# A change to a kernel

A Trainium2 kernel in Tile for eight cores. Each change is traced through the code before it is run; then its result is given, and at the end why.

## The inputs

From the reference program:

~~~python
kernel_name = 'mk_adj_ffn_d2_adj_r2_dc3b48'
~~~

The reference program's inputs, by name, type and shape, before any split over the cores:

~~~text
x: bfloat16 [32, 256, 128]
adj: bfloat16 [32, 256, 256]
L0_gnn_W_rel: bfloat16 [128, 128]
L0_gnn_b_rel: bfloat16 [128]
L0_gnn_W_root: bfloat16 [128, 128]
L0_gnn_ln_gamma: bfloat16 [128]
L0_gnn_ln_beta: bfloat16 [128]
L0_ffn_Wr: bfloat16 [128, 8]
L0_ffn_br: bfloat16 [8]
L0_ffn_W1: bfloat16 [8, 128, 256]
L0_ffn_b1: bfloat16 [8, 256]
L0_ffn_W2: bfloat16 [8, 256, 128]
L0_ffn_b2: bfloat16 [8, 128]
L0_ffn_gamma: bfloat16 [128]
L0_ffn_beta: bfloat16 [128]
L1_gnn_W_t: bfloat16 [128, 128]
L1_gnn_b_t: bfloat16 [128]
L1_gnn_W_h: bfloat16 [128, 128]
L1_gnn_theta: bfloat16 [128, 128]
L1_ffn_router_w: bfloat16 [8, 128]
L1_ffn_w1: bfloat16 [8, 341, 128]
L1_ffn_w2: bfloat16 [8, 128, 341]
L1_ffn_w3: bfloat16 [8, 341, 128]
~~~

## The kernel

This version passes the check below.

~~~python
from contextlib import ExitStack
from concourse import bass, mybir
from concourse.masks import make_identity
from concourse.kernels.custom_comms.mesh import tile_mesh_allgather_device
ALL = [list(range(8))]
AF = mybir.ActivationFunctionType
OP = mybir.AluOpType
AX = mybir.AxisListType
F32 = mybir.dt.float32
BF = mybir.dt.bfloat16
U32 = mybir.dt.uint32
EPS = 1e-5
H = 341
HC = [(0, 128), (128, 128), (256, 85)]
BUFS = {"h": 4, "m": 2, "y": 1, "g": 1}
W3O, W2O, WTOT = 384, 768, 1152
def input_shard_spec():
    s = ("core_a", "core_b", "hbm")
    sh = (s, None, None)
    return {"x": sh, "adj": sh, "L1_ffn_w1": sh, "L1_ffn_w2": sh, "L1_ffn_w3": sh}
def kernel(tc, ins, outs):
    nc = tc.nc
    out = outs[0]
    V, S, T, G = nc.vector, nc.scalar, nc.tensor, nc.gpsimd
    with tc.sbuf_pool(name="cst", bufs=1) as cst, tc.sbuf_pool(name="wk", bufs=2) as wk, \
            tc.psum_pool(name="ps", bufs=2) as ps, \
            tc.tile_pool(name="dr", bufs=1, space=bass.MemoryType.DRAM) as dr, ExitStack() as ctx:
        def sb(shape, dt, name):
            return cst.tile(shape, dt, name=name)
        def pt_(name, tag="h"):
            return ps.tile([128, 4, 128], BF, name=name, tag=tag, bufs=BUFS[tag])
        def pp(name, tag, shape=(128, 4, 128), dt=F32):
            return ps.tile(list(shape), dt, name=name, tag=tag, bufs=BUFS[tag])
        def ph(name, shape=(128, 4, 128)):
            return pp(name, "h", shape)
        def pm(name, shape=(128, 4, 128)):
            return pp(name, "m", shape)
        def py(name, shape=(128, 4, 128)):
            return pp(name, "y", shape)
        act_order = ExitStack()
        act_order.enter_context(tc.manual_schedule(engines={mybir.EngineType.Activation}))
        S.preload_act_table_set("natural_log_exp_and_others")
        jz = sb([128, 256], BF, "jz")
        V.memset(jz[:], 0.0)
        jk = pp("jk", "g", (128, 256))
        def warm(k):
            for _ in range(k):
                tc.keep_in_program_order(T.matmul(jk[:], lhsT=jz[:, 0:128], rhs=jz[:], start=True, stop=True))
        warm(13)
        epsA = sb([128, 1], F32, "epsA")
        G.memset(epsA[:], EPS)
        epsB = sb([128, 1], F32, "epsB")
        G.memset(epsB[:], EPS * EPS)
        ones_r = sb([1, 128], BF, "ones_r")
        G.memset(ones_r[:], 1.0)
        mh = sb([128, 8], F32, "mh")
        G.memset(mh[:], -0.5)
        ones_c = sb([128, 1], BF, "ones_c")
        G.memset(ones_c[:], 1.0)
        m256 = sb([128, 128], F32, "m256")
        G.memset(m256[:], 1.0 / 256.0)
        ident = sb([128, 128], BF, "ident")
        make_identity(nc, ident[:])
        mine = sb([128, WTOT], BF, "mine")
        G.memset(mine[:], 0.0)
        wall = sb([128, 8, WTOT], BF, "wall")
        adjT = [sb([128, 2, 2, 256], BF, f"adjT{X}") for X in range(2)]
        adjN = [sb([128, 2, 2, 256], BF, f"adjN{X}") for X in range(2)]
        xb = [sb([128, 4, 128], BF, f"xb{X}") for X in range(2)]
        adj = [sb([128, 4, 256], BF, f"adj{X}") for X in range(2)]
        nc.sync.dma_start(out=xb[0][:].rearrange("p (b h) c -> p b (h c)", b=2), in_=ins["x"][0:2].rearrange("b (p h) c -> p b (h c)", h=2))
        brel = sb([1, 128], BF, "brel")
        nc.scalar.dma_start(out=brel[:], in_=ins["L0_gnn_b_rel"][:].unsqueeze(0))
        nc.scalar.dma_start(out=adj[0][:].rearrange("p (b h) c -> p b (h c)", b=2), in_=ins["adj"][0:2].rearrange("b (p h) c -> p b (h c)", h=2))
        nc.sync.dma_start(out=xb[1][:].rearrange("p (b h) c -> p b (h c)", b=2), in_=ins["x"][2:4].rearrange("b (p h) c -> p b (h c)", h=2))
        wrr = sb([128, 256], BF, "wrr")
        nc.scalar.dma_start(out=wrr[:, 0:128], in_=ins["L0_gnn_W_rel"][:, :])
        nc.scalar.dma_start(out=wrr[:, 128:256], in_=ins["L0_gnn_W_root"][:, :])
        def col(name, key):
            t0 = sb([128, 1], BF, name + "0")
            nc.sync.dma_start(out=t0[:], in_=ins[key][:].unsqueeze(1))
            t = sb([128, 1], F32, name)
            G.tensor_copy(t[:], t0[:])
            return t
        g_gam = col("g_gam", "L0_gnn_ln_gamma")
        g_bet = col("g_bet", "L0_gnn_ln_beta")
        nc.sync.dma_start(out=adj[1][:].rearrange("p (b h) c -> p b (h c)", b=2), in_=ins["adj"][2:4].rearrange("b (p h) c -> p b (h c)", h=2))
        def row(name, key, n):
            t = sb([1, n], BF, name)
            nc.sync.dma_start(out=t[:], in_=ins[key][:].unsqueeze(0))
            return t
        def full(name, key, shape, src=None):
            t = sb(shape, BF, name)
            nc.sync.dma_start(out=t[:], in_=src if src is not None else ins[key][:, :])
            return t
        w1n = sb([128, 3, 128], BF, "w1n")
        w3n = sb([128, 3, 128], BF, "w3n")
        for key, dst in (("L1_ffn_w1", w1n), ("L1_ffn_w3", w3n)):
            nc.sync.dma_start(out=dst[:, 0:2, :], in_=ins[key][0, 0:256, :].rearrange("(k p) c -> p k c", k=2))
            nc.sync.dma_start(out=dst[:85, 2, :], in_=ins[key][0, 256:341, :])
        w2n = full("w2n", "", [128, H], ins["L1_ffn_w2"][0])
        wr0 = full("wr0", "L0_ffn_Wr", [128, 8])
        br0 = full("br0", "", [128, 8], ins["L0_ffn_br"][:].unsqueeze(0).broadcast_to([128, 8]))
        W1 = full("W1", "", [128, 8, 256], ins["L0_ffn_W1"].rearrange("e d f -> d e f"))
        b1 = full("b1", "L0_ffn_b1", [8, 256])
        W2 = sb([128, 8, 2, 128], BF, "W2")
        nc.sync.dma_start(out=W2[:].rearrange("p e k d -> p (e k) d"), in_=ins["L0_ffn_W2"].rearrange("e (k p) d -> p (e k) d", p=128))
        b2 = full("b2", "L0_ffn_b2", [8, 128])
        fgam = full("fgam", "", [128, 128], ins["L0_ffn_gamma"][:].unsqueeze(0).broadcast_to([128, 128]))
        fbet = full("fbet", "", [128, 128], ins["L0_ffn_beta"][:].unsqueeze(0).broadcast_to([128, 128]))
        th0 = full("th0", "L1_gnn_theta", [128, 128])
        wh = full("wh", "L1_gnn_W_h", [128, 128])
        wt = full("wt", "L1_gnn_W_t", [128, 128])
        bt = row("bt", "L1_gnn_b_t", 128)
        rw = full("rw", "L1_ffn_router_w", [8, 128])
        def stats(src, nm, n=4):
            st = sb([128, n, 6], F32, nm + "st")
            mv = sb([128, n, 2], F32, nm + "mv")
            for i in range(n):
                V.bn_stats(st[:, i, :], src[:, i, :])
            for i in range(n):
                V.bn_aggr(mv[:, i, :], st[:, i, :])
            return mv
        def rstd_act(mv, nm):
            r = sb([128, 4], F32, nm + "r")
            S.activation(r[:], mv[:, :, 1], AF.Ln, bias=epsA[:])
            S.activation(r[:], r[:], AF.Exp, scale=-0.5)
            return r
        def rstd_pow(mv, nm):
            r = sb([128, 4], F32, nm + "r")
            V.tensor_scalar(r[:], mv[:, :, 1], EPS, None, OP.add)
            G.tensor_tensor(r[:], r[:], mh[:, 0:4], op=OP.pow)
            return r
        def exp_from_tanh(t, nm):
            den = sb(list(t.shape), F32, nm + "den")
            V.tensor_scalar(den[:], t[:], -1.0, 1.0, OP.mult, OP.add)
            V.reciprocal(den[:], den[:])
            V.scalar_tensor_tensor(t[:], t[:], 1.0, den[:], OP.add, OP.mult)
        def norm_dve(src, mv, r, nm):
            o = sb([128, 4, 128], BF, nm)
            for i in range(4):
                V.tensor_scalar(o[:, i, :], src[:, i, :], mv[:, i, 0:1], r[:, i:i + 1], OP.subtract, OP.mult)
            return o
        def norm_split(src, mv, r, nm):
            o = sb([128, 4, 128], BF, nm)
            nmr = sb([128, 4], F32, nm + "n")
            V.scalar_tensor_tensor(nmr[:], mv[:, :, 0], -1.0, r, OP.mult, OP.mult)
            for i in range(4):
                if i % 2:
                    S.activation(o[:, i, :], src[:, i, :], AF.Identity, bias=nmr[:, i:i + 1], scale=r[:, i:i + 1])
                else:
                    V.tensor_scalar(o[:, i, :], src[:, i, :], mv[:, i, 0:1], r[:, i:i + 1], OP.subtract, OP.mult)
            return o
        def transpose4(src, nm, tag="h"):
            p = pt_(nm + "p", tag)
            for i in range(4):
                T.transpose(p[:, i, :], src[:, i, :], ident[:])
            return p
        def fl(t):
            return t[:].rearrange("p a t -> p (a t)")
        def bias_mm(dst, rowv):
            T.matmul(dst[:].rearrange("p a t -> p (a t)"), lhsT=ones_r[:], rhs=rowv[:].unsqueeze(1).broadcast_to([1, 4, 128]), start=True, stop=False)
        x1, xlT = [None, None], [None, None]
        wrc = sb([128, 8], F32, "wrc")
        meanp = None
        def l0_gnn(X):
            mv = stats(xb[X], f"a{X}")
            rr = sb([128, 2, 4], F32, f"rr{X}")
            S.activation(rr[:, 0, :], mv[:, :, 1], AF.Ln, bias=epsA[:])
            S.activation(rr[:, 1, :], mv[:, :, 1], AF.Ln, bias=epsB[:], scale=1.0 + EPS)
            S.activation(rr[:], rr[:], AF.Exp, scale=-0.5)
            h0 = norm_dve(xb[X], mv, rr[:, 1, :], f"h0{X}")
            nb = sb([128, 4], F32, f"nb{X}")
            V.scalar_tensor_tensor(nb[:], mv[:, :, 0], -1.0, rr[:, 0, :], OP.mult, OP.mult)
            s1 = sb([128, 4], F32, f"sp{X}")
            V.tensor_scalar(s1[:], rr[:, 0, :], 1.0, None, OP.add)
            yield
            p = transpose4(h0, f"hT{X}", "m")
            hT = sb([128, 4, 128], BF, f"hT{X}")
            V.tensor_scalar(hT[:], p[:], g_gam[:], g_bet[:], OP.mult, OP.add)
            yield
            cv = cvs[X]
            hw = pm(f"hw{X}")
            for i in range(4):
                T.matmul(hw[:, i, :], lhsT=hT[:, i, :], rhs=wrr[:, 0:128], start=True, stop=True)
            hwr = sb([128, 4, 128], BF, f"hwr{X}")
            S.copy(hwr[:], hw[:])
            yield
            xx0 = sb([128, 4, 128], F32, f"xx0{X}")
            for i in range(4):
                G.tensor_scalar(xx0[:, i, :], xb[X][:, i, :], s1[:, i:i + 1], nb[:, i:i + 1], OP.mult, OP.add)
            for i in range(4):
                T.matmul(cv[:, i, :], lhsT=hT[:, i, :], rhs=wrr[:, 128:256], start=False, stop=False)
            for i in range(4):
                b, ih = divmod(i, 2)
                for jh in range(2):
                    T.matmul(cv[:, i, :], lhsT=adjT[X][:, b, jh, ih * 128:(ih + 1) * 128], rhs=hwr[:, 2 * b + jh, :], start=False, stop=(i == 3 and jh == 1))
            x1t = sb([128, 4, 128], F32, f"x1{X}")
            V.scalar_tensor_tensor(x1t[:], cv[:], 0.0, xx0[:], OP.max, OP.add)
            x1[X] = x1t
            yield
            mv = stats(x1t, f"b{X}")
            r1 = rstd_act(mv, f"b{X}")
            yield
            xl = norm_split(x1t, mv, r1[:], f"xl{X}")
            for b in range(2):
                for h in range(2):
                    T.matmul(meanp[:, 2 * X + b:2 * X + b + 1], lhsT=xl[:, 2 * b + h, :], rhs=ones_c[:], start=(h == 0), stop=(h == 1))
            yield
            p = transpose4(xl, f"xlT{X}", "m")
            t = sb([128, 4, 128], BF, f"xlT{X}")
            V.tensor_copy(t[:], p[:])
            xlT[X] = t
        def adj_T(X, b, tag):
            if True:
                p = pt_(f"at{X}{b}", tag)
                for jh in range(2):
                    for ih in range(2):
                        T.transpose(p[:].rearrange("p (j i) t -> p j i t", j=2)[:, jh, ih, :], adj[X][:, 2 * b + ih, jh::2], ident[:])
                S.copy(adjT[X][:, b], p[:].rearrange("p (j i) t -> p j (i t)", j=2))
        gens = [l0_gnn(X) for X in range(2)]
        def step(gs):
            for g in gs:
                next(g, None)
        step(gens)
        adj_T(0, 0, "h")
        adj_T(0, 1, "h")
        cvs = [ph(f"cv{X}") for X in range(2)]
        for X in range(2):
            bias_mm(cvs[X], brel)
        warm(6)
        step(gens[:1])
        adj_T(1, 0, "y")
        adj_T(1, 1, "y")
        step(gens[1:])
        step(gens)
        deg = py("deg", (128, 8))
        step(gens)
        warm(14)
        meanp = pp("meanp", "h", (128, 4))
        V.tensor_copy(wrc[:], wr0[:])
        step(gens)
        step(gens)
        for X in range(2):
            for b in range(2):
                for ih in range(2):
                    for jh in range(2):
                        T.matmul(deg[:, 4 * X + 2 * b + ih:4 * X + 2 * b + ih + 1], lhsT=adjT[X][:, b, jh, ih * 128:(ih + 1) * 128], rhs=ones_c[:],
                                 start=(jh == 0), stop=(jh == 1))
        degs = sb([128, 8], F32, "degs")
        V.tensor_scalar(degs[:], deg[:], 1e-6, None, OP.add)
        norm = sb([128, 8], F32, "norm")
        G.tensor_tensor(norm[:], degs[:], mh[:], op=OP.pow)
        dg = sb([128, 8, 128], BF, "dg")
        G.tensor_tensor(dg[:], ident[:].unsqueeze(1).broadcast_to([128, 8, 128]), norm[:].unsqueeze(2).broadcast_to([128, 8, 128]), op=OP.mult)
        th = sb([128, 128], BF, "th")
        G.tensor_scalar(th[:], th0[:], 0.5, None, OP.mult)
        whn = sb([128, 128], BF, "whn")
        G.tensor_scalar(whn[:], wh[:], -0.5, None, OP.mult)
        x1b = []
        for X in range(2):
            t = sb([128, 4, 128], F32, f"x1b{X}")
            G.tensor_tensor(t[:], x1[X][:], fbet[:].unsqueeze(1).broadcast_to([128, 4, 128]), op=OP.add)
            x1b.append(t)
        warm(4)
        prod = sb([128, 4, 8], F32, "prod")
        V.tensor_tensor(prod[:], meanp[:].unsqueeze(2).broadcast_to([128, 4, 8]), wrc[:].unsqueeze(1).broadcast_to([128, 4, 8]), op=OP.mult)
        lg = pm("lg", (128, 4, 8))
        T.matmul(lg[:].rearrange("p b e -> p (b e)"), lhsT=m256[:], rhs=prod[:].rearrange("p b e -> p (b e)"), start=True, stop=True)
        warm(6)
        lo = sb([128, 4, 8], F32, "lo")
        V.tensor_tensor(lo[:], lg[:], br0[:].unsqueeze(1).broadcast_to([128, 4, 8]), op=OP.add)
        m1 = sb([128, 4], F32, "m1")
        V.tensor_reduce(m1[:], lo[:], axis=AX.X, op=OP.max)
        V.tensor_tensor(lo[:], lo[:], m1[:].unsqueeze(2).broadcast_to([128, 4, 8]), op=OP.subtract)
        p1 = sb([128, 4, 8], F32, "p1")
        S.activation(p1[:], lo[:], AF.Exp)
        S.preload_act_table(AF.Gelu)
        s1 = sb([128, 4], F32, "s1r")
        V.tensor_reduce(s1[:], p1[:], axis=AX.X, op=OP.add)
        V.reciprocal(s1[:], s1[:])
        V.tensor_tensor(p1[:], p1[:], s1[:].unsqueeze(2).broadcast_to([128, 4, 8]), op=OP.mult)
        ld = sb([128, 8], F32, "ld")
        V.tensor_reduce(ld[:], p1[:].rearrange("p b e -> p e b"), axis=AX.X, op=OP.add)
        lds = sb([128, 8, 8], F32, "lds")
        tile_mesh_allgather_device(tc, lds[:], ld[:], "R p f -> S p R f", replica_groups=ALL)
        step(gens)
        for i, (n, o0) in enumerate(((w1n, 0), (w3n, W3O))):
            p = pp(f"pw{i}", "m", (128, 512), BF)
            for k, (o, m) in enumerate(HC):
                T.transpose(p[:, o:o + m], n[:m, k, :], ident[:m, :m])
            V.tensor_copy(mine[:, o0:o0 + H], p[:, :H])
        p = pp("pw2", "m", (128, 512), BF)
        for k, (o, m) in enumerate(HC):
            T.transpose(p[:m, k * 128:(k + 1) * 128], w2n[:, o:o + m], ident[:])
        V.tensor_copy(mine[:, W2O:W2O + 256], p[:, 0:256])
        V.tensor_copy(mine[:85, W2O + 256:W2O + 384], p[:85, 256:384])
        tile_mesh_allgather_device(tc, wall[:], mine[:], "R p f -> S p R f", replica_groups=ALL)
        rwp = ps.tile([128, 8], BF, name="rwp", tag="m", bufs=BUFS["m"])
        T.transpose(rwp[:], rw[:], ident[:8, :8])
        rwT = sb([128, 8], BF, "rwT")
        V.tensor_copy(rwT[:], rwp[:])
        for X in range(2):
            for b in range(2):
                p = ph(f"ant{X}{b}")
                for jh in range(2):
                    for ih in range(2):
                        T.matmul(p[:, 2 * jh + ih, :], lhsT=adj[X][:, 2 * b + ih, jh::2], rhs=dg[:, 4 * X + 2 * b + ih, :],
                                 start=(jh == 0 and ih == 0), stop=(jh == 1 and ih == 1))
                for jh in range(2):
                    c = 4 * X + 2 * b + jh
                    S.activation(adjN[X][:, b, jh], p[:].rearrange("p (j i) t -> p j (i t)", j=2)[:, jh], AF.Copy, scale=norm[:, c:c + 1])
        warm(22)
        sc = sb([128, 8], F32, "sc")
        V.tensor_reduce(sc[:], lds[:].rearrange("p r e -> p e r"), axis=AX.X, op=OP.add)
        V.reciprocal(sc[:], sc[:])
        V.tensor_scalar(sc[:], sc[:], 5.0, 1.0, OP.mult, OP.min)
        p2 = sb([128, 4, 8], F32, "p2")
        V.tensor_tensor(p2[:], p1[:], sc[:].unsqueeze(1).broadcast_to([128, 4, 8]), op=OP.mult)
        mx = sb([128, 4, 8], F32, "mx")
        ix = sb([128, 4, 8], U32, "ix")
        for b in range(4):
            V.max(mx[:, b, :], p2[:, b, :])
            V.max_index(ix[:, b, :], mx[:, b, :], p2[:, b, :])
        ixc = sb([1, 4, 2], U32, "ixc")
        V.tensor_copy(ixc[:], ix[0:1, :, 0:2])
        ixf = sb([8, 4, 2], F32, "ixf")
        V.tensor_copy(ixf[:], ix[0:8, :, 0:2])
        pidx = sb([8, 1], F32, "pidx")
        G.iota(pidx[:], pattern=[[0, 1]], base=0, channel_multiplier=1, allow_small_or_imprecise_dtypes=True)
        ohT = sb([8, 4, 2], F32, "ohT")
        V.tensor_scalar(ohT[:], ixf[:], pidx[:], None, OP.is_equal)
        ohTb = sb([8, 4, 2], BF, "ohTb")
        V.tensor_copy(ohTb[:], ohT[:])
        b1p = pm("b1p", (128, 2, 8))
        for k in range(2):
            T.matmul(b1p[:, k, :], lhsT=b1[:, k * 128:(k + 1) * 128], rhs=ohTb[:].rearrange("e b k -> e (b k)"), start=True, stop=True)
        _, regs = nc.values_load_multi_w_load_instructions(
            ixc[:].rearrange("p b k -> p (b k)"), engines=[mybir.EngineType.PE], min_val=0, max_val=7,
            skip_runtime_bounds_check_because="max_index over 8 values")
        V.tensor_tensor(p2[:], mx[:], mx[:, :, 0:1].broadcast_to([128, 4, 8]), op=OP.subtract)
        S.activation(p2[:], p2[:], AF.Tanh, scale=0.5)
        b1s = sb([128, 2, 8], F32, "b1s")
        S.copy(b1s[:], b1p[:])
        tw = sb([128, 4, 2], F32, "tw")
        wdb = sb([8, 4], BF, "wdb")
        def top2_weights():
            exp_from_tanh(p2, "p2")
            s2 = sb([128, 4], F32, "s2r")
            V.tensor_reduce(s2[:], p2[:], axis=AX.X, op=OP.add)
            V.reciprocal(s2[:], s2[:])
            V.tensor_tensor(tw[:, :, 0], p2[:, :, 0], p2[:, :, 1], op=OP.subtract)
            V.tensor_tensor(tw[:, :, 0], tw[:, :, 0], s2[:], op=OP.mult)
            S.activation(tw[:, :, 0], tw[:, :, 0], AF.Tanh, scale=0.5)
            V.tensor_scalar(tw[:, :, 1], tw[:, :, 0], -0.5, 0.5, OP.mult, OP.add)
            V.tensor_scalar(tw[:, :, 0], tw[:, :, 0], 0.5, 0.5, OP.mult, OP.add)
            wdk = sb([8, 4, 2], F32, "wdk")
            V.tensor_tensor(wdk[:], ohT[:], tw[0:8], op=OP.mult)
            V.tensor_tensor(wdb[:], wdk[:, :, 0], wdk[:, :, 1], op=OP.add)
        def unit(U, X, c0, n, HT, YT, ET):
            W = n * 128
            nb_ = n // 2
            last = n - 1
            sl = slice(c0, c0 + n)
            bulk = n == 4
            def t_(nm, dt=BF):
                return sb([128, n, 128], dt, nm + U)
            def p_(nm, tag, dt=F32):
                return pp(nm + U, tag, (128, n, 128), dt)
            def transpose_n(src, nm, tag):
                p = p_(nm + "p", tag, BF)
                for i in range(n):
                    T.transpose(p[:, i, :], src[:, i, :], ident[:])
                return p
            def fill(t, k):
                for _ in range(k):
                    T.matmul(fl(t)[:, 0:256], lhsT=jz[:, 0:128], rhs=jz[:], start=True, stop=True)
            def rstd(mv, nm):
                r = sb([128, n], F32, nm + U)
                V.tensor_scalar(r[:], mv[:, :, 1], EPS, None, OP.add)
                G.tensor_tensor(r[:], r[:], mh[:, 0:n], op=OP.pow)
                return r
            def normalize(src, mv, r, nm):
                o = t_(nm)
                nmr = sb([128, n], F32, nm + "n" + U)
                V.scalar_tensor_tensor(nmr[:], mv[:, :, 0], -1.0, r[:], OP.mult, OP.mult)
                for i in range(n):
                    if i % 2:
                        S.activation(o[:, i, :], src[:, i, :], AF.Identity, bias=nmr[:, i:i + 1], scale=r[:, i:i + 1])
                    else:
                        V.tensor_scalar(o[:, i, :], src[:, i, :], mv[:, i, 0:1], r[:, i:i + 1], OP.subtract, OP.mult)
                return o
            hg = {}
            for b in range(nb_):
                lb = c0 // 2 + b
                gb = 2 * X + lb
                for k in range(2):
                    er = regs[2 * gb + k]
                    hp = pp(f"hp{U}{b}{k}", HT, (128, 2, 256))
                    hs = sb([128, 2, 256], BF, f"hs{U}{b}{k}")
                    for f in range(2):
                        T.matmul(hp[:, f, :], lhsT=W1[:, bass.ds(er, 1), f * 128:(f + 1) * 128].rearrange("p o f -> p (o f)"),
                                 rhs=xlT[X][:, 2 * lb:2 * lb + 2, :].rearrange("p a t -> p (a t)"), start=True, stop=True)
                    for f in range(2):
                        S.activation(hs[:, f, :], hp[:, f, :], AF.Gelu, bias=b1s[:, f, 2 * gb + k:2 * gb + k + 1])
                    hg[b, k] = hs
                    if U == "0" and k == 0:
                        yield
            for (b, k), hs in hg.items():
                gb = 2 * X + c0 // 2 + b
                V.tensor_scalar(hs[:], hs[:], tw[:, gb, k:k + 1], None, OP.mult)
            yield
            yp = p_("yp", YT)
            fill(yp, n)
            for i in range(n):
                T.matmul(yp[:, i, :], lhsT=xlT[X][:, c0 + i, :], rhs=ident[:], start=(i == 0), stop=False)
            for i in range(n):
                gb = 2 * X + c0 // 2 + i // 2
                T.matmul(yp[:, i, :], lhsT=wdb[:, gb:gb + 1].broadcast_to([8, 128]), rhs=b2[:], start=False, stop=False)
            for b in range(nb_):
                gb = 2 * X + c0 // 2 + b
                for k in range(2):
                    er = regs[2 * gb + k]
                    for f in range(2):
                        for h in range(2):
                            i = 2 * b + h
                            T.matmul(yp[:, i, :], lhsT=hg[b, k][:, f, h * 128:(h + 1) * 128],
                                     rhs=W2[:, bass.ds(er, 1), f, :].rearrange("p o d -> p (o d)"), start=False, stop=(i == last and k == 1 and f == 1))
            yield
            mv = stats(yp, "c" + U, n)
            r1 = rstd(mv, "cr")
            yield
            yn = t_("yn")
            if U != "0":
                nmr = sb([128, n], F32, "cn" + U)
                V.scalar_tensor_tensor(nmr[:], mv[:, :, 0], -1.0, r1[:], OP.mult, OP.mult)
            for i in range(n):
                if U != "0":
                    S.activation(yn[:, i, :], yp[:, i, :], AF.Identity, bias=nmr[:, i:i + 1], scale=r1[:, i:i + 1])
                else:
                    V.tensor_scalar(yn[:, i, :], yp[:, i, :], mv[:, i, 0:1], r1[:, i:i + 1], OP.subtract, OP.mult)
            x2 = t_("x2", F32)
            V.tensor_tensor(yn[:], yn[:], fgam[:].unsqueeze(1).broadcast_to([128, n, 128]), op=OP.mult)
            V.tensor_tensor(x2[:], yn[:], x1b[X][:, sl, :], op=OP.add)
            yield
            mv = stats(x2, "d" + U, n)
            r1 = rstd(mv, "dr")
            zt = p_("zt", HT)
            fill(zt, 2 * n)
            T.matmul(fl(zt), lhsT=ones_r[:], rhs=bt[:].unsqueeze(1).broadcast_to([1, n, 128]), start=True, stop=False)
            yield
            xl = normalize(x2, mv, r1, "xm")
            p = transpose_n(xl, "xmT", HT)
            xT = t_("xmT")
            V.tensor_copy(xT[:], p[:])
            yield
            zth = p_("zth", HT)
            for i in range(n):
                T.matmul(zth[:, i, :], lhsT=xT[:, i, :], rhs=th[:], start=True, stop=True)
            fth = t_("fth")
            S.copy(fth[:], zth[:])
            for i in range(n):
                T.matmul(zt[:, i, :], lhsT=xT[:, i, :], rhs=wt[:], start=False, stop=(i == last))
            tg = t_("tg")
            S.activation(tg[:], zt[:], AF.Tanh, scale=0.5)
            yield
            u = p_("u", YT)
            fill(u, n)
            for i in range(n):
                T.matmul(u[:, i, :], lhsT=xT[:, i, :], rhs=whn[:], start=(i == 0), stop=False)
            for i in range(n):
                ih = i % 2
                b = c0 // 2 + i // 2
                for jh in range(2):
                    T.matmul(u[:, i, :], lhsT=adjN[X][:, b, jh, ih * 128:(ih + 1) * 128], rhs=fth[:, 2 * (i // 2) + jh, :], start=False, stop=(i == last and jh == 1))
            o = p_("zh", HT)
            fill(o, n)
            for i in range(n):
                T.matmul(o[:, i, :], lhsT=xT[:, i, :], rhs=wh[:], start=(i == 0), stop=False)
            yield
            gu = t_("gu")
            V.scalar_tensor_tensor(gu[:], tg[:], 1.0, u[:], OP.add, OP.mult)
            T.matmul(fl(o), lhsT=ident[:], rhs=fl(gu), start=False, stop=True)
            mn = t_("mn")
            exps.append(S.activation(mn[:], o[:], AF.Exp))
            x3 = t_("x3", F32)
            V.scalar_tensor_tensor(x3[:], o[:], 0.0, x2[:], OP.max, OP.add)
            V.scalar_tensor_tensor(x3[:], mn[:], 1.0, x3[:], OP.min, OP.add)
            x3s[U] = x3
            yield
            mv = stats(x3, "e" + U, n)
            r1 = rstd(mv, "er")
            yield
            xl = normalize(x3, mv, r1, "xn")
            p = transpose_n(xl, "xnT", ET)
            xT = t_("xnT")
            V.tensor_copy(xT[:], p[:])
            xlT3[U] = xT
            yield
            lgp = pp("lgp" + U, ET, (128, n, 8))
            for i in range(n):
                T.matmul(lgp[:, i, :], lhsT=xT[:, i, :], rhs=rwT[:], start=True, stop=True)
            mx2 = sb([128, n, 8], F32, "mx2" + U)
            for i in range(n):
                V.max(mx2[:, i, :], lgp[:, i, :])
            gl = sb([128, n, 8], F32, "gl" + U)
            V.tensor_tensor(gl[:], lgp[:], mx2[:, :, 0:1].broadcast_to([128, n, 8]), op=OP.subtract)
            msk = sb([128, n, 8], F32, "msk" + U)
            V.tensor_tensor(msk[:], lgp[:], mx2[:, :, 1:2].broadcast_to([128, n, 8]), op=OP.is_ge)
            S.activation(gl[:], gl[:], AF.Tanh, scale=0.5)
            V.tensor_scalar(gl[:], gl[:], -0.5, 0.5, OP.mult, OP.add)
            V.reciprocal(gl[:], gl[:])
            sm = sb([128, n], F32, "sm" + U)
            V.tensor_reduce(sm[:], gl[:], axis=AX.X, op=OP.add)
            V.tensor_scalar(sm[:], sm[:], -8.0, 1e-9, OP.add, OP.mult)
            V.scalar_tensor_tensor(gl[:], gl[:], -1.0, msk[:], OP.add, OP.mult)
            dn = sb([128, n], F32, "dn" + U)
            V.tensor_reduce(dn[:], gl[:], axis=AX.X, op=OP.add)
            V.tensor_tensor(dn[:], dn[:], sm[:], op=OP.add)
            V.reciprocal(dn[:], dn[:])
            glb = sb([128, n, 8], BF, "glb" + U)
            V.tensor_tensor(glb[:], gl[:], dn[:].unsqueeze(2).broadcast_to([128, n, 8]), op=OP.mult)
            yield
            xg = []
            if U != "0":
                p = pp("gtp" + U, ET, (8, W), BF)
                for i in range(n):
                    T.transpose(p[:, i * 128:(i + 1) * 128], glb[:, i, :], ident[:])
                gT = sb([8, W], BF, "gT" + U)
                V.tensor_copy(gT[:], p[:])
                gd = dr.tile([8, W], BF, name="gd" + U)
                nc.sync.dma_start(out=gd[:], in_=gT[:])
            for e0 in range(0, 8, 2):
                t = sb([128, 2, W], BF, f"xg{U}{e0}")
                if U == "0":
                    if e0 % 4 == 0:
                        g4 = pp(f"gbp{U}{e0}", HT, (128, 4, W), BF)
                    for j in range(2):
                        for i in range(n):
                            T.transpose(g4[:, e0 % 4 + j, i * 128:(i + 1) * 128], glb[:, i, e0 + j:e0 + j + 1].broadcast_to([128, 128]), ident[:])
                    g2 = g4[:, e0 % 4:e0 % 4 + 2]
                else:
                    g2 = sb([128, 2, W], BF, f"gb{U}{e0}")
                    nc.sync.dma_start(out=g2[:], in_=gd[e0:e0 + 2, :].unsqueeze(0).broadcast_to([128, 2, W]))
                V.tensor_tensor(t[:], g2[:] if U != "0" else g2, fl(xT).unsqueeze(1).broadcast_to([128, 2, W]), op=OP.mult)
                xg += [t[:, 0, :], t[:, 1, :]]
            xgs[U] = xg
        x3s, xlT3, xgs, exps = {}, {}, {}, []
        u0 = unit("0", 0, 0, 2, "h", "y", "h")
        u1 = unit("1", 0, 2, 2, "h", "g", "g")
        uB = unit("B", 1, 0, 4, "m", "m", "m")
        next(u0)
        top2_weights()
        next(u0)
        next(u0)
        next(u1)
        next(uB)
        S.preload_act_table(AF.Exp)
        act_order.close()
        LB = 4
        for t in range(12):
            for u, lag in ((u0, 0), (u1, 2), (uB, LB)):
                if t >= lag:
                    next(u, None)
        NP, LAG = 12, 3
        late = {0: (uB, u1), 4: (u1,), 6: (uB,), 8: (uB,), 13: (uB,)}
        blocks = (("0", 0), ("1", 0), ("B", 0), ("B", 2))
        hbs, ys = {}, {}
        def up(g):
            bi, q = divmod(g, NP)
            U, i0 = blocks[bi]
            tag = "m" if bi >= 2 and q % 3 == 2 else "h"
            h1 = pp("h1", tag, (128, 2, 256))
            h3 = pp("h3", tag, (128, 2, 256))
            for j in range(2):
                e, k = divmod(2 * q + j, 3)
                T.matmul(h1[:, j, :], lhsT=wall[:, e, 128 * k:128 * (k + 1)],
                         rhs=xlT3[U][:, i0:i0 + 2, :].rearrange("p a t -> p (a t)"), start=True, stop=True)
            for j in range(2):
                e, k = divmod(2 * q + j, 3)
                T.matmul(h3[:, j, :], lhsT=wall[:, e, W3O + 128 * k:W3O + 128 * (k + 1)],
                         rhs=xgs[U][e][:, i0 * 128:i0 * 128 + 256], start=True, stop=True)
            s1 = wk.tile([128, 2, 256], BF, name="s1", tag="s1", bufs=6)
            with ExitStack() as es:
                for x in exps if g < 4 else ():
                    es.enter_context(tc.issue_after(x.ins))
                S.activation(s1[:], h1[:], AF.Silu)
            hb = wk.tile([128, 2, 256], BF, name="hb", tag="hb", bufs=8)
            if (q % 2 == 1 if bi < 2 else q % 3 == 2 and g < 4 * NP - 3):
                h3s = wk.tile([128, 2, 256], BF, name="h3s", tag="h3s", bufs=3)
                S.copy(h3s[:], h3[:])
                G.tensor_tensor(hb[:], h3s[:], s1[:], op=OP.mult)
            else:
                V.tensor_tensor(hb[:], h3[:], s1[:], op=OP.mult)
            hbs[g] = hb
        def down(g):
            bi, q = divmod(g, NP)
            U, i0 = blocks[bi]
            if q == 0:
                ys[bi] = pp(f"y{bi}", "g" if bi % 2 else "y", (128, 2, 128))
            y, hb = ys[bi], hbs[g]
            for j in range(2):
                e, k = divmod(2 * q + j, 3)
                for i in range(2):
                    T.matmul(y[:, i, :], lhsT=hb[:, j, i * 128:(i + 1) * 128], rhs=wall[:, e, W2O + 128 * k:W2O + 128 * (k + 1)],
                             start=(q == 0 and j == 0 and i == 0), stop=(q == NP - 1 and j == 1 and i == 1))
            if q == NP - 1:
                ob = sb([128, 256], BF, f"ob{bi}")
                V.scalar_tensor_tensor(ob[:], fl(y), -1.0, x3s[U][:, i0:i0 + 2, :].rearrange("p a t -> p (a t)"), OP.add, OP.add)
                ev = sb([128, 8, 256], BF, f"ev{bi}")
                done.append((bi, ob, ev))
        done = []
        with tc.manual_schedule(engines={mybir.EngineType.PE}):
            for g in range(4 * NP + LAG):
                if g < 4 * NP:
                    up(g)
                if g >= LAG:
                    down(g - LAG)
                for u in late.get(g, ()):
                    next(u, None)
                while done:
                    bi, ob, ev = done.pop()
                    tile_mesh_allgather_device(tc, ev[:], ob[:], "R p f -> S p R f", replica_groups=ALL)
                    nc.sync.dma_start(out=out.rearrange("(r b) (p h) c -> b p r (h c)", r=8, h=2)[bi], in_=ev[:])
~~~

## The check

Each version is built for the chip and then run in the instruction-level simulator with its race detector on. The run must end, and the outputs must be finite and agree with the reference within bounds. A version can fail by a data race, a semaphore race, a deadlock, NaN or inf, wrong values, a read of memory that it has not written, or a refusal by the build. The simulator fills memory that was never written with NaN and refuses most reads of bytes that still belong to an earlier tile. Tile gives a tile its slot at its first write; tiles of one tag take their slots in the order in which the code first writes them, while other ready work may be reordered; a deadlock over slots is found when the kernel is built.

## Change 1, to the kernel above

~~~diff
--- before.py
+++ after.py
@@ -377,8 +377,7 @@
                     T.matmul(fl(t)[:, 0:256], lhsT=jz[:, 0:128], rhs=jz[:], start=True, stop=True)
             def rstd(mv, nm):
                 r = sb([128, n], F32, nm + U)
-                V.tensor_scalar(r[:], mv[:, :, 1], EPS, None, OP.add)
-                G.tensor_tensor(r[:], r[:], mh[:, 0:n], op=OP.pow)
+                G.scalar_tensor_tensor(r[:], mv[:, :, 1], EPS, mh[:, 0:n], OP.add, OP.pow)
                 return r
             def normalize(src, mv, r, nm):
                 o = t_(nm)
@@ -521,8 +520,12 @@
             glb = sb([128, n, 8], BF, "glb" + U)
             V.tensor_tensor(glb[:], gl[:], dn[:].unsqueeze(2).broadcast_to([128, n, 8]), op=OP.mult)
             yield
-            xg = []
-            if U != "0":
+            xg = xgs[U] = []
+            def gated(g2, e0):
+                t = sb([128, 2, W], BF, f"xg{U}{e0}")
+                V.tensor_tensor(t[:], g2, fl(xT).unsqueeze(1).broadcast_to([128, 2, W]), op=OP.mult)
+                xg.extend([t[:, 0, :], t[:, 1, :]])
+            if bulk:
                 p = pp("gtp" + U, ET, (8, W), BF)
                 for i in range(n):
                     T.transpose(p[:, i * 128:(i + 1) * 128], glb[:, i, :], ident[:])
@@ -530,21 +533,20 @@
                 V.tensor_copy(gT[:], p[:])
                 gd = dr.tile([8, W], BF, name="gd" + U)
                 nc.sync.dma_start(out=gd[:], in_=gT[:])
-            for e0 in range(0, 8, 2):
-                t = sb([128, 2, W], BF, f"xg{U}{e0}")
-                if U == "0":
-                    if e0 % 4 == 0:
-                        g4 = pp(f"gbp{U}{e0}", HT, (128, 4, W), BF)
-                    for j in range(2):
-                        for i in range(n):
-                            T.transpose(g4[:, e0 % 4 + j, i * 128:(i + 1) * 128], glb[:, i, e0 + j:e0 + j + 1].broadcast_to([128, 128]), ident[:])
-                    g2 = g4[:, e0 % 4:e0 % 4 + 2]
-                else:
+                for e0 in range(0, 8, 2):
                     g2 = sb([128, 2, W], BF, f"gb{U}{e0}")
                     nc.sync.dma_start(out=g2[:], in_=gd[e0:e0 + 2, :].unsqueeze(0).broadcast_to([128, 2, W]))
-                V.tensor_tensor(t[:], g2[:] if U != "0" else g2, fl(xT).unsqueeze(1).broadcast_to([128, 2, W]), op=OP.mult)
-                xg += [t[:, 0, :], t[:, 1, :]]
-            xgs[U] = xg
+                    gated(g2[:], e0)
+            else:
+                for e0 in (0, 4):
+                    g4 = pp(f"gbp{U}{e0}", HT if U == "0" else ET, (128, 4, W), BF)
+                    for j in range(4):
+                        for i in range(n):
+                            T.transpose(g4[:, j, i * 128:(i + 1) * 128], glb[:, i, e0 + j:e0 + j + 1].broadcast_to([128, 128]), ident[:])
+                    for j in (0, 2):
+                        gated(g4[:, j:j + 2], e0 + j)
+                    if U == "1" and e0 == 0:
+                        yield
         x3s, xlT3, xgs, exps = {}, {}, {}, []
         u0 = unit("0", 0, 0, 2, "h", "y", "h")
         u1 = unit("1", 0, 2, 2, "h", "g", "g")
@@ -563,7 +565,7 @@
                 if t >= lag:
                     next(u, None)
         NP, LAG = 12, 3
-        late = {0: (uB, u1), 4: (u1,), 6: (uB,), 8: (uB,), 13: (uB,)}
+        late = {0: (u1, uB), 6: (uB,), 7: (u1,), 8: (uB,), 9: (u1,), 15: (uB,)}
         blocks = (("0", 0), ("1", 0), ("B", 0), ("B", 2))
         hbs, ys = {}, {}
         def up(g):
~~~

### Trace

1. The hunks, in order.
 - `rstd`: the V add and G pow become one `G.scalar_tensor_tensor` over `mv[:, :, 1]`, `EPS` and `mh[:, 0:n]`, into `r` (SBUF, fp32, [128, n]).
 - `xg = xgs[U] = []`: the list is published early, and a helper `gated` writes tiles `xg{U}{e0}`.
 - `if bulk:` replaces `if U != "0":`, so unit 1 leaves the DRAM route (`gT1`, `gd1`, `gb1*`).
 - The `else` loop takes tiles `gbp{U}0` and `gbp{U}4`, tag "h" for unit 0 and "g" for unit 1. Unit 1 gains a yield between the two.
 - `late` is retimed: u1 at g = 0, 7, 9 and uB at 0, 6, 8, 15.

2. `rstd` arithmetic. By the operator order used elsewhere in the kernel, such as `V.scalar_tensor_tensor(x3[:], o[:], 0.0, x2[:], OP.max, OP.add)`, the result is (in0 op0 scalar) op1 in1. That gives (var + 1e-5) ** -0.5, because `G.memset(mh[:], -0.5)` fills all 8 columns and n is at most 4. The value is the same as before.

3. Is the new operand set legal on GpSimd? `mv` comes from `sb([128, n, 2], F32, ...)`, `mh` and `r` from `sb`, so all are in SBUF and the rule that GpSimd cannot touch PSUM is not met. Shapes are [128, n] on all three, and the step of 8 bytes in `mv[:, :, 1]` is fp32-aligned. The kernel already runs pow on G in `G.tensor_tensor(..., op=OP.pow)` and a two-op form in `G.tensor_scalar(... OP.mult, OP.add)`. Whether the builder takes this combined form on that engine is not printed, and the Trainium skill does not say; this stays a residual build risk.

4. Ordering of that instruction. The removed V add was the producer that G waited for; now G reads `mv`, written by `V.bn_aggr`. Both are pool tiles, so the framework records the read-after-write and places the semaphore. `r` has one writer fewer. Its readers in `normalize` and in the `yn` code follow as before. The old same-engine chain needs no replacement.

5. Yield counts. Unit 0 has one extra yield in the `hg` loop. All units then yield 12 times: after scaling (1), `yp` (2), stats (3), `x2` (4), `zt` (5), `xmT` (6), `tg` (7), `u` and `o` (8), `x3` (9), stats (10), `xnT` (11), `glb` (12). The next call runs the gating.

6. State before the `up` loop. u0 is at 2 and gets 12 calls: t = 9 reaches 12, t = 10 finishes, and `next(u, None)` absorbs t = 11. u1 is at 1 and gets 10 calls (t = 2..11): it stands at 11. uB is at 1 and gets 8 (t = 4..11): it stands at 9. The new yield lies past yield 12, so these positions do not move. `exps` holds all three Exp instructions, since step 9 is reached by each.

7. The new `late`. At g = 0, u1 goes to 12 (`lgp1`, `glb1`) and uB to 10. At g = 6 uB goes to 11 and at 8 to 12. At g = 7 u1 makes `gbp10` and stops at the new yield. At g = 9 u1 makes `gbp14` and ends. At g = 15 uB ends. No call is missing.

8. Could `up` index a half-filled list, now that `xgs[U]` is published empty? Block "1" begins at g = 12, and e runs from 0 to divmod(23, 3)[0] = 7. By g = 9, four `gated` calls have extended the list to 8 entries. Block "B" begins at g = 24, and its list is full at 15. Unit 0's is full before g = 0. Entry order is e0 + j = 0, 2, 4, 6, two each, so `xgs[U][e]` meets expert e.

9. Closures in `gated`. `xT` is rebound once at `xnT`, before `gated` is defined, and never after. `t` and `e0` are locals of the helper. Names become xg10, xg12, xg14 and xg16, one each; the allocations shrink by `gT1` and the four 1024-byte `gb1` tiles.

10. Gate contents. For unit 1, `T.transpose(g4[:, j, i*128:...], glb[:, i, e0+j:e0+j+1].broadcast_to([128,128]), ident)` puts gate of token t, expert e0 + j, on every partition, at column i*128 + t. That matches `fl(xT)`, whose columns are also i*128 + t. The old broadcast of row `gd[e]` held the same matrix, so values agree. Middle trip e0 = 0, j = 2: `gated(g4[:, 2:4], 2)` has shape [128, 2, 256], equal to the broadcast of `fl(xT)`.

11. PSUM size and rules. `gbp` is 4 * 256 * 2 = 2048 bytes, exactly one bank. Transposes write bf16 to bf16 with 128-element runs starting on 4-byte boundaries, the form in which the Trainium skill's PSUM page says every element lands at its own address. Such a transpose overwrites whatever its flag, so clearing the bank's bits loses no data. `V.tensor_tensor` has one PSUM input and one SBUF input.

12. Tag "g", one slot: can it lock? The order of first writes for the tail is `xnTp1`, `lgp1`, `gbp10` (g = 7), `gbp14` (g = 9), `y1` at `down(12)` (g = 15), `y3` at g = 39. `lgp1` is freed by `V.max`, the subtract and the mask. These need only matmuls issued at g = 0. `gbp10` is freed by two V multiplies needing `xT` and transposes already issued on PE. `gbp14` likewise, before `y1`. PE is in program order there, yet each wait points to earlier PE work only; the chain is acyclic. Had the second half come after g = 15 it would have met the live `y1`; g = 9 avoids that.

13. Tags "h" and "m". Unit 0 still takes two "h" banks in the same order, `gbp00` then `gbp04`; now four transposes precede the two multiplies, and nothing later is awaited. uB takes `xnTpB`, `lgpB`, `gtpB` on "m" at 6, 8, 15, while `up` uses "m" first at g = 26. uB's DMAs follow `gdB` through tracked tiles. Moving them from 13 to 15 leaves them traced before the `up(24)` readers.

14. Bank conflicts: PE writing `gbp14` while V reads `gbp10` in the same bank? They share the only "g" slot, so the release of `gbp10`, which depends on all its accessors, comes before the first write of `gbp14`. That closes the suspicion.

15. Weighing. No ordering, slot or value fault appears. The riskiest new access is unit 1's use of the single "g" bank, closed by `9: (u1,)` falling before `down(12)` at g = 15 and by the tile release. The remaining doubt is a build refusal of the G three-operand instruction, which the printed lines do not establish. The forecast is a pass.

Verdict before the run: it passes the check (chance of passing: 77 in 100).

### Result

The version was refused by the build.

~~~text
ValueError: I-718: Engine Pool is invalid for TensorScalarPtr instruction. Must be DVE. A scalar_tensor_tensor runs only on the Vector engine (DVE), and the compiler refuses the program. Use nc.vector.scalar_tensor_tensor
~~~

## Trying a fix

Step 3 left exactly this open as a build risk: the message's Pool is `G`, and its scalar_tensor_tensor is the line `G.scalar_tensor_tensor(r[:], mv[:, :, 1], EPS, mh[:, 0:n], OP.add, OP.pow)` in `rstd`, which the compiler accepts on the Vector engine only. The repair keeps pow on `G`, as in `rstd_pow`, and moves the add there too with `G.tensor_scalar`; every other scalar_tensor_tensor is already on `V`.

~~~diff
--- before.py
+++ after.py
@@ -378,5 +378,6 @@
             def rstd(mv, nm):
                 r = sb([128, n], F32, nm + U)
-                G.scalar_tensor_tensor(r[:], mv[:, :, 1], EPS, mh[:, 0:n], OP.add, OP.pow)
+                G.tensor_scalar(r[:], mv[:, :, 1], EPS, None, OP.add)
+                G.tensor_tensor(r[:], r[:], mh[:, 0:n], op=OP.pow)
                 return r
             def normalize(src, mv, r, nm):
~~~

Both forms already run on `G` in the passing kernel: `G.tensor_scalar` with a None second scalar for `th`, and `G.tensor_tensor` with `OP.pow`. The add stays off the Vector engine, as the change wanted, and the value is unchanged. Both instructions cover the same partitions and Tile orders them on `r`. What remains is a fault in the gating or in `late` that the early refusal hid; the slot order on tag "g" recounts as free of a cycle. Chance of passing: 82 in 100.

The patched version passed the check.

The run confirms that the patch cures the refusal and that the gating and the new `late` table pass together with it; neither was run alone, and the patched version was not run on a chip. The patch gives up the fusion: `rstd` is two instructions again, now both on `G`, with the add still off `V`. The `rstd_pow` named in the text before the patch is defined but not called; the pow on `G` runs elsewhere, in `norm`. No other line shows the slip.

## Why change 1 failed

The rule that decides the case comes from the build's message: a `scalar_tensor_tensor` is bound to one engine by its instruction kind, whatever its operators and operands. The fp32 SBUF tiles and the intended value (var + EPS) ** -0.5 play no part.

Before the change `unit`'s `rstd` was protected by its split into two instructions, `V.tensor_scalar` and `G.tensor_tensor` with `OP.pow`, each of a kind that its engine takes.

On a chip. The build refuses this version, so no program exists and nothing reaches a chip.

The trace in hindsight. Step 3 met the deciding line and let it go. It argued legality from `G.tensor_tensor(..., op=OP.pow)` and the two-op `G.tensor_scalar(... OP.mult, OP.add)`, which are other instructions, and filed the rest as "a residual build risk" that step 15 then outweighed. Printed code gave a hint, not proof: in the first kernel `scalar_tensor_tensor` appears many times and always on `V`, and the old `rstd` split one formula over two engines.

Step 5 names unit 0's extra yield in the `hg` loop and counts the 12 others correctly for units 0 and B. Its "All units" leaves out the yield that the change adds to unit 1 between `gbp10` and `gbp14`: in the changed code units 0 and 1 yield 13 times in all and unit B 12. Steps 6 and 7 take that yield into account, so the conclusions there stand.

Step 13 counts four transposes before the two multiplies of unit 0. With `j` over 4 and `i` over n = 2 there are eight for each `gbp` tile. Still nothing later is awaited, so its conclusion stands.

Steps 12 and 14 on tag "g" agree with the patched version's pass.

To carry over. When a change moves or fuses arithmetic onto GpSimd, check that the exact instruction is one that engine accepts, not merely that its operators and operands are; `scalar_tensor_tensor` is refused there and belongs on `nc.vector`.
